# A change to a kernel

A Trainium2 kernel in raw Bass. Each change is traced through the code before it is run; then its result is given, and at the end why.

## The inputs

From the reference program:

~~~python
kernel_name = 'mk_decoder_postln_d1_seqx_r4_9ede7a'
~~~

The reference program's inputs, by name, type and shape:

~~~text
x: float32 [4, 512, 512]
fside_BxS2xS2_0: float32 [4, 512, 512]
ctx_1024: float32 [4, 512, 256]
L0_attn_Wq: float32 [512, 512]
L0_attn_bq: float32 [512]
L0_attn_Wk: float32 [512, 512]
L0_attn_bk: float32 [512]
L0_attn_Wv: float32 [512, 512]
L0_attn_bv: float32 [512]
L0_attn_Wg: float32 [512, 512]
L0_attn_bg: float32 [512]
L0_attn_Wo: float32 [512, 512]
L0_attn_bo: float32 [512]
L0_ffn_gate_w: float32 [8, 512]
L0_ffn_w1: float32 [1408, 512]
L0_ffn_w3: float32 [1408, 512]
L0_ffn_w2: float32 [512, 1408]
L0_ffn_a1: float32 [8, 16, 512]
L0_ffn_b1: float32 [8, 1408, 16]
L0_ffn_a3: float32 [8, 16, 512]
L0_ffn_b3: float32 [8, 1408, 16]
L0_ffn_a2: float32 [8, 16, 1408]
L0_ffn_b2: float32 [8, 512, 16]
~~~

## The kernel

This version passes the check below. Parts that the changes do not touch are left out, as marked.

~~~python
from contextlib import ExitStack
import concourse.bass as bass
from concourse import mybir
F32 = mybir.dt.float32
F32R = mybir.dt.float32r
BF16 = mybir.dt.bfloat16
ALU = mybir.AluOpType
ACT = mybir.ActivationFunctionType
AX = mybir.AxisListType
P = 128
B = 4
T = 512
D = 512
# ... lines 14 to 17 left out
KT = D // P
# ... lines 19 to 22 left out
LN_EPS = 1e-5
DEN_EPS = 1e-6
Q_EPS = 1e-6
# ... lines 26 to 31 stand in the diff
R = 16
LORA_SCALE = 2.0
NU = 2 * P + E
UP = 2 * D + 2 * P
DOWN = P + D
FAR = -3.0e38
N_TILES = B * FT
RING = 4
# ... lines 40 to 46 stand in the diff
    if b == 0 and (f, late) in ((5, 1), (6, 0)):
        return f - 5
    step = 2 * (f - (5 if b == 1 else 7)) + late
    return step if b + 1 < B and (2 if b == 0 else 0) <= step <= 7 else None
# ... lines 51 to 59 stand in the diff
               (WB0, WB0 + 1, UM0, UM0 + 1), (UM0 + 2, UM0 + 3))
def ring_order():
    early, beside = [], []
    def attention(b, t, *items):
        early.extend(("a", b, t, item) for item in items)
    def expert(e, which, *items):
        early.extend(("e", e, which, item) for item in items)
    def prepared(*items):
        early.extend(("p", 0, 0, item) for item in items)
    attention(0, 0, PQ, PK, PV, PG)
    attention(0, 1, PQ, PK)
    for b in range(B):
        for t in range(TT):
# ... lines 73 to 75 left out
            if b and t == 1:
                expert(b - 1, 0, RS, SS)
# ... lines 78 to 81 left out
            if b and t == 3:
                expert(b - 1, 1, RS, SS)
            if not last and (b, t) != (0, 0):
                attention(nb, nt, PK)
            if b and t == 2:
                expert(b - 1, 0, SW, WT0, WT1)
# ... lines 88 to 93 left out
            if b and t == 1:
                expert(b - 1, 0, XT0, XT1)
            if b and t == 3 and not last:
                expert(b - 1, 1, XT0)
            if b and t == 2:
                expert(b - 1, 0, *OX)
            attention(b, t, AT)
# ... lines 101 to 112 stand in the diff
    prepared(UM0, UM0 + 1, MT, UM0 + 2, UM0 + 3, WB0, WB0 + 1)
    for n in range(N_TILES):
        b, f = divmod(n, FT)
        for late in range(2):
            e, which, items = expert_beside(b, f, late) or (0, 0, ())
            beside.extend(("e", e, which, item) for item in items)
            step = prepare_phase(b, f, late)
            if step is not None:
                beside.extend(("p", b + 1, 0, item) for item in PHASE_ITEMS[step])
    return early, beside
def ring_places():
    early, beside = ring_order()
    places, count = {}, [0] * RING
    for banks, items in ((RING, early), (2, beside)):
        for n, item in enumerate(items):
            assert item not in places
            places[item] = n % banks, count[n % banks]
# ... lines 130 to 134 left out
def slot(b, t, item):
    k, before = PLACES["a", b, t, item]
    return k, before, before + 1
def expert_slot(e, which, item):
    k, before = PLACES["e", e, which, item]
    return k, before, before + 1
def aux_slot(b, item):
    return PLACES["p", b, 0, item]
def down_pieces():
    at = {}
    for b in range(B):
        first = b * FT
# ... lines 147 to 160 left out
def need(engine, semaphore, count):
    if count > 0:
        engine.wait_ge(semaphore, count)
# ... lines 164 to 167 left out
def moments(dve, stats, part, mean, var_eps, wait):
    dve.tensor_tensor(part[:, :, 0:2], stats[:, :, 1:3], stats[:, :, 4:6], ALU.add)
    wait(dve.tensor_tensor(part[:, :, 2], stats[:, :, 1], stats[:, :, 4], ALU.subtract))
    dve.tensor_scalar(mean, part[:, :, 0], 0.5, None, ALU.mult)
    dve.tensor_scalar(part[:, :, 3], part[:, :, 1], 1.0 / D, LN_EPS, ALU.mult, ALU.add)
    wait(dve.scalar_tensor_tensor(part[:, :, 4], part[:, :, 2], 0.25, part[:, :, 2], ALU.mult, ALU.mult))
    return dve.tensor_tensor(var_eps, part[:, :, 3], part[:, :, 4], ALU.add)
# ... lines 175 to 184 left out
class Region:
    def __init__(self, nc, start, size):
        self.nc, self.at, self.end = nc, start, start + size
    def take(self, name, shape, dtype=F32):
        size = 2 if dtype == BF16 else 4
        for extent in shape[1:]:
            size *= extent
        size = -(-size // 32) * 32
        assert self.at + size <= self.end, (name, self.at, size, self.end)
        tensor = self.nc.alloc_sbuf_tensor_at(name, shape, dtype, offset=self.at)
        self.at += size
        return tensor
def decoder_layer(nc, a, out):
# ... lines 198 to 203 stand in the diff
            return ctx.enter_context(nc.semaphore(name))
        def sems(name):
            return [sem(name + "1"), sem(name + "2")]
# ... lines 207 to 211 left out
        def over(size):
            first = region(size)
            return first, Region(nc, first.at, size)
        small = region(23200)
        ident = small.take("ident", [P, P])
        ident16 = small.take("ident16", [P, P], BF16)
        a_hi = small.take("a_hi", [P, KT, NU], F32R)
        a_lo = small.take("a_lo", [P, KT, NU], F32R)
        act_in = small.take("act_in", [P, TT, D // 2])
        x3_even = small.take("x3_even", [P, TT, D])
        bias_part = small.take("bias_part", [P, 2])
        stats = small.take("stats", [P, TT, 6])
        part = small.take("part", [P, TT, 5])
# ... lines 225 to 231 stand in the diff
        inverse = small.take("inverse", [P, 2, TT])
        e_stats = stats
        e_part = small.take("e_part", [P, TT, 5])
        e_mean = small.take("e_mean", [P, TT])
        e_rstd = small.take("e_rstd", [P, 3, TT])
        e_shift = e_mean
        desc = small.take("desc", [P, E])
        weight = small.take("weight", [P, 2, TT])
        before, odd = over(57344)
        x1 = before.take("x1", [P, TT, D])
        w_raw = before.take("w_raw", [P, KT, D])
# ... lines 243 to 249 stand in the diff
        qwT = before.take("qwT", [P, KT, D], BF16)
        fT_hi_odd = odd.take("fT_hi_odd", [P, KT, T], F32R)
# ... lines 252 to 262 left out
        before, after = over(16384)
# ... lines 264 to 266 left out
        before, after = over(16384)
# ... lines 268 to 270 left out
        before, after = over(32768)
# ... lines 272 to 277 left out
        before, after = over(16384)
# ... lines 279 to 291 left out
        before, after = over(16384)
# ... lines 293 to 301 left out
        before, after = over(16384)
# ... lines 303 to 309 left out
        before, after = over(8192)
# ... lines 311 to 315 left out
        before, after = over(23552)
# ... lines 317 to 343 left out
        def expert_tokens(e, i, which):
            if i:
                return w_raw
            return act_in if which else (x_tok if e == B - 1 else x1)
# ... lines 348 to 351 left out
        ring = [ctx.enter_context(nc.psum_tensor(f"ring{i}", [P, 512], F32)) for i in range(RING)]
# ... lines 353 to 358 left out
        w_loaded = [[sem(f"w_loaded{i}_{c}") for c in range(KT)] for i in range(5)]
# ... lines 360 to 364 left out
        xT_loaded = sems("xT_loaded")
# ... lines 366 to 368 left out
        filled = [sem(f"filled{i}") for i in range(RING)]
        drained = [sem(f"drained{i}") for i in range(RING)]
# ... lines 371 to 388 left out
        std_ready = sem("std_ready")
        rstd_ready = sem("rstd_ready")
# ... lines 391 to 397 stand in the diff
        s_ready = sems("s_ready")
        x_scaled = sems("x_scaled")
        w_scaled = sems("w_scaled")
        scale_ready = sems("scale_ready")
        shifted = sems("shifted")
        q_ready = sems("q_ready")
# ... lines 404 to 465 left out
        def passed(engine, semaphores, *item):
# ... lines 467 to 470 left out
        def _(sp):
# ... lines 472 to 474 left out
            for i in range(5):
                for c in range(KT):
                    if i >= 3:
                        sp.wait_ge(w_lo_ready, KT * (i - 3) + c + 1)
                    sp.dma_start(staging[i % 3][:, c, :], wT[i][bass.ts(c, P), :]).then_inc(w_loaded[i][c], 16)
# ... lines 480 to 482 left out
            def load_w(e, which):
                C = CHANNELS[which]
# ... lines 485 to 490 left out
                sp.dma_start(w_raw[:, :, 0:C], (w1, w2)[which][bass.ts(e, D), :]
                             .rearrange("(t p) d -> p t d", p=P)).then_inc(ew_loaded[which], 16)
# ... lines 493 to 509 left out
            def load_x3(b):
# ... lines 511 to 518 left out
                sp.dma_start(x3[b % 2][:, :, :], x2_dram[bass.ts(b, T), :].rearrange("(t p) d -> p t d", p=P))\
# ... lines 520 to 527 left out
            def load_b2():
                for item in (XC0 + 2, XC0 + 3):
                    passed(sp, filled, "p", 1, 0, item)
# ... lines 531 to 542 left out
                sp.dma_start(down_raw[:, n % 2, :], stream_down[n % FT, :, :]).then_inc(down_loaded[n % 2], 16)
            def store_out(b):
                for h in range(2):
# ... lines 546 to 551 stand in the diff
                if b:
# ... lines 553 to 558 stand in the diff
                    if b:
                        store_x2(b - 1)
# ... lines 561 to 597 left out
        def _(pool):
            for s in range(2):
                pool.memset(v_ext[:, s, :, DK:E1], 1.0).then_inc(v_ones_ready, 1)
            def split(b, t):
                need(pool, xhi_ready, tile_no(b, t))
                pool.tensor_tensor(xT_lo[:, t % 2, :, :], xT_raw[:, t % 2, :, :],
                                   xT_hi[:, t % 2, :, :].bitcast(F32), ALU.subtract).then_inc(xlo_ready, 1)
            def rotate(b, t):
                sin = ropes[:, 1, t, :].rearrange("p (two i) -> p two i", two=2).unsqueeze(1)\
                    .to_broadcast([P, H, 2, DK // 2])
                for i, item in enumerate((PQ, PK)):
                    k, _, done = slot(b, t, item)
                    pool.wait_ge(drained[k], done)
                    if not (tile_no(b, t) == 1):
                        need(pool, feat_ready, 2 * (tile_no(b, t) - 1) - 1 + i)
                    q4 = qk[:, bass.ts(i, D)].rearrange("p (h two i) -> p h two i", i=DK // 2, two=2)
                    b4 = rot_b[:, bass.ts(i, D)].rearrange("p (h two i) -> p h two i", i=DK // 2, two=2)
                    pool.tensor_tensor(b4, q4[:, :, ::-1, :], sin, ALU.mult).then_inc(rot_b_ready, 1)
                    if i == 0:
                        pool.tensor_tensor(rot_a[:, 0:D].rearrange("p (h i) -> p h i", i=DK),
                                           qk[:, 0:D].rearrange("p (h i) -> p h i", i=DK),
                                           ropes[:, 0, t, :].unsqueeze(1).to_broadcast([P, H, DK]), ALU.mult)\
                            .then_inc(rot_a_ready, 1)
            def residual(b, t):
                if t == 0:
                    pool.wait_ge(x_loaded, b * 16 + 16)
                pool.tensor_tensor(x_tok[:, t, :], x_tok[:, t, :], bo_bc[:, :], ALU.add).then_inc(xres_ready, 1)
            def scale_weights(e, which):
                C = CHANNELS[which]
                passed(pool, drained, "e", e, which, SS)
                pool.tensor_tensor(scaled(e, 1, which), w_raw[:, :, 0:C],
                                   rows[:, 1, 0:C].unsqueeze(1).to_broadcast([P, TT, C]),
                                   ALU.mult).then_inc(w_scaled[which], 1)
            def expert_residual(e, t):
                passed(pool, drained, "e", e, 1, OX[t])
# ... lines 633 to 648 left out
            def adapter_rows(b):
                pool.wait_ge(coef_ready, 2 * b + 2)
                if b == 1:
                    passed(pool, filled, "e", B - 1, 0, WT1)
                if b == B - 1:
                    passed(pool, filled, "e", B - 1, 1, WT0)
# ... lines 655 to 669 left out
            for b in range(B):
                for t in range(TT):
                    which, odd_tile = divmod(t, 2)
# ... lines 673 to 713 left out
        def _(act):
            for dst, src in ((bias_part[:, :], a["bias_parts"]), (att[:, :], a["bias_rows"]),
                             (gate[:, :], a["bias_pick"]), (ident[:, :], a["ident"]), (mask[:, :], a["head_mask"]),
                             (ropes[:, :, :, :], rope), (bo_bc[:, :], bo), (desc[:, :], a["descending"])):
                act.dma_start(dst, src).then_inc(consts_loaded, 16)
            def x_hi(b, t):
                need(act, xT_loaded[t % 2], 16 * (b * 2 + t // 2 + 1))
                if not (tile_no(b, t) <= 2):
                    k, _, done = slot(*ahead(b, t, -2), PG)
# ... lines 723 to 732 left out
            def qk_out(b, t, item):
                k, _, done = slot(b, t, item)
# ... lines 735 to 740 left out
            def v_out(b, t):
                k, _, done = slot(b, t, PV)
# ... lines 743 to 748 left out
            def gate_out(b, t):
                k, _, done = slot(b, t, PG)
# ... lines 751 to 754 left out
                act.activation(gate[:, :], ring[k][:, :], ACT.Tanh, scale=0.5).then_inc(drained[k], 1)
# ... lines 756 to 763 left out
            def qT_out(b, t):
                k, _, done = slot(b, t, QT)
# ... lines 766 to 769 left out
            def attT_hi(b, t):
                k, _, done = slot(b, t, AT)
                act.wait_ge(filled[k], done)
                if not (tile_no(b, t) == 1):
                    before = ahead(b, t, -1)
                    k_out, _, done = slot(*before, OUT)
# ... lines 776 to 778 left out
            def roots(e, which):
                kc = CHANNELS[which] // P
                act.wait_ge(ratio_ready[which], e + 1)
                act.activation(tiny[:, 2, 0:kc], tiny[:, 1, 0:kc], ACT.Sqrt).then_inc(root_ready[which], 1)
            def channel_rows(e, which):
                C = CHANNELS[which]
                for i, item in enumerate((RS, SS)):
                    k, _, done = expert_slot(e, which, item)
                    act.wait_ge(filled[k], done)
                    act.activation(rows[:, i, 0:C], ring[k][:, 0:C], ACT.Copy).then_inc(drained[k], 1)
# ... lines 789 to 797 left out
            def transposed_out(e, which, i):
                if (e, which) == (B - 1, 1):
                    act.wait_ge((hid_ready, z_masked)[i], (2 * 2 * FT, 4)[i])
                for j in range(CHANNELS[which] // P // 2):
                    k, _, done = expert_slot(e, which, ((XT0, XT1), (WT0, WT1))[i][j])
# ... lines 803 to 806 left out
            def scales_row(e, which):
                k, _, done = expert_slot(e, which, SW)
                act.wait_ge(filled[k], done)
                act.activation(rows[:, 0, :], ring[k][:, :], ACT.Copy).then_inc(drained[k], 1)
# ... lines 811 to 845 left out
            def x_high(b, pair):
# ... lines 847 to 854 left out
                for c in (2 * pair, 2 * pair + 1):
# ... lines 856 to 859 left out
                    act.activation(fT_hi[b % 2][:, c, :], ring[k][:, :], ACT.Copy).then_inc(fT_hi_ready, 1)
# ... lines 861 to 863 left out
            def rows_high(b, pair):
# ... lines 865 to 871 left out
                for a in (2 * pair, 2 * pair + 1):
                    k, before = aux_slot(b, UM0 + a)
                    act.wait_ge(filled[k], before + 1)
                    act.activation(umT_hi[b % 2][:, a, :], ring[k][:, :], ACT.Copy).then_inc(um_hi_ready, 1)
# ... lines 876 to 884 left out
            def weight_out(b, a):
# ... lines 886 to 889 left out
                act.activation(weightT[b % 2][:, a, :], ring[k][:, :], ACT.Copy).then_inc(drained[k], 1)
# ... lines 891 to 925 left out
            for b in range(B):
                for t in range(TT):
                    which, odd_tile = divmod(t, 2)
# ... lines 929 to 1054 left out
        def _(dve):
# ... lines 1056 to 1063 left out
            dve.tensor_copy(ident16[:, :], ident[:, :]).then_inc(ident16_ready, 1)
# ... lines 1065 to 1073 left out
            dve.scalar_tensor_tensor(bias_hl[:, :], att[:, :], bias_part[:, 1:2], feat[:, 0:D],
                                     ALU.mult, ALU.add).then_inc(bias_ready, 1)
            for i in (2, 3):
                weight_low(i)
            def rotated_sum(b, t, i):
# ... lines 1079 to 1081 left out
                if i:
                    k, _, done = slot(b, t, PK)
# ... lines 1084 to 1096 left out
            def mask_state(b, t, c):
                dve.wait_ge(s_updated, 2 * (tile_no(b, t) - 1) + c + 1)
                need(dve, num_ready, 2 * (tile_no(b, t) - 1))
                dve.tensor_tensor(s_bd[:, c, :, :].rearrange("p (a g) n -> p a g n", a=2),
                                  s_ps[:, :, 0:2 * GE].rearrange("p a (g n) -> p a g n", g=2),
                                  mask[:, :].unsqueeze(1).unsqueeze(1).to_broadcast([P, 2, 2, GE]),
                                  ALU.mult).then_inc(s_masked, 1)
            def attend(b, t):
                need(dve, num_ready, 2 * tile_no(b, t))
                n4 = n_ps[:, :, 0:2 * GE].rearrange("p a (h e) -> p a h e", e=E1)
                dve.tensor_scalar(rden[:, 0, :].rearrange("p (a h) -> p a h", a=2), n4[:, :, :, DK],
                                  DEN_EPS, 2.0, ALU.add, ALU.mult).then_inc(den_ready, 1)
                k, _, done = slot(b, t, PG)
                dve.wait_ge(drained[k], done)
                if not (tile_no(b, t) == 1):
                    before = ahead(b, t, -1)
                    k, _, done = slot(*before, AT)
                    dve.wait_ge(filled[k], done)
                for a in range(2):
                    half = bass.ts(a, D // 2)
                    dve.scalar_tensor_tensor(att[:, half].rearrange("p (h e) -> p h e", e=DK),
                                             gate[:, half].rearrange("p (h e) -> p h e", e=DK), 1.0,
                                             n4[:, a, :, 0:DK], ALU.add, ALU.mult).then_inc(gated, 1)
                need(dve, den_ready, tile_no(b, t))
                dve.reciprocal(rden[:, 1, :], rden[:, 0, :]).then_inc(rden_ready, 1)
                need(dve, rden_ready, tile_no(b, t))
                need(dve, gated, 2 * tile_no(b, t))
                att3 = att[:, :].rearrange("p (h e) -> p h e", e=DK)
                dve.tensor_tensor(att3, att3, rden[:, 1, :].unsqueeze(2).to_broadcast([P, H, DK]), ALU.mult)\
                    .then_inc(att_ready, 1)
            def attT_lo(b, t):
                k, _, _ = slot(b, t, AT)
                need(dve, att_hi_ready, tile_no(b, t))
                dve.tensor_tensor(att_lo[:, :, :], ring[k][:, :].rearrange("p (g t) -> p g t", g=KT),
                                  att_hi[:, :, :].bitcast(F32), ALU.subtract).then_inc(drained[k], 1)
            def add_residual(b, t):
                k, _, done = slot(b, t, OUT)
                dve.wait_ge(filled[k], done)
                need(dve, xres_ready, tile_no(b, t))
                dve.tensor_tensor(x_tok[:, t, :], ring[k][:, :], x_tok[:, t, :], ALU.add).then_inc(drained[k], 1)
                dve.wait_ge(drained[k], done)
                dve.bn_stats(stats[:, t, :], x_tok[:, t, :]).then_inc(stats_ready, 1)
            def waiter(semaphore, before):
                level = [0]
                def wait(ins):
                    level[0] += 1
# ... lines 1143 to 1149 stand in the diff
                    .then_inc(var_ready, 1)
            def normalise(b):
                dve.wait_ge(std_ready, b + 1)
                dve.reciprocal(rstd[:, 2, :], rstd[:, 1, :]).then_inc(rstd_ready, 1)
# ... lines 1154 to 1156 left out
                for t in range(TT):
                    dve.tensor_scalar((x_tok if b == B - 1 else x1)[:, t, :], x_tok[:, t, :], mean[:, t:t + 1],
# ... lines 1159 to 1191 stand in the diff
            def scale_tokens(e, which):
                C = CHANNELS[which]
                if which == 0 and e:
                    dve.wait_ge(x2_stored, 32 * e)
                passed(dve, drained, "e", e, which, RS)
                dve.tensor_tensor(scaled(e, 0, which), expert_tokens(e, 0, which)[:, :, 0:C],
                                  rows[:, 0, 0:C].unsqueeze(1).to_broadcast([P, TT, C]),
                                  ALU.mult).then_inc(x_scaled[which], 1)
            def quantise(e, which, i):
                row_scale(e, which, i)
# ... lines 1202 to 1208 stand in the diff
                dve.tensor_scalar(scale[:, i, :], row_max[:, i, :], Q_EPS, 1.0 / QMAX, ALU.max, ALU.mult)\
                    .then_inc(scale_ready[which], 1)
                dve.wait_ge(scale_ready[which], 2 * e + i + 1)
                link(dve.reciprocal(inverse[:, i, :], scale[:, i, :]))
            def round_rows(e, which, i):
                out = scaled(e, i, which)
                for t in range(TT):
                    dve.tensor_scalar(out[:, t, :], out[:, t, :], inverse[:, i, t:t + 1], ROUND,
                                      ALU.mult, ALU.add).then_inc(shifted[which], 1)
            def linear_out(e, which, tiles=range(TT)):
                passed(dve, drained, "e", e, which, SW)
                for t in tiles:
                    k, _, done = expert_slot(e, which, OX[t])
                    dve.wait_ge(filled[k], done)
                    dve.scalar_tensor_tensor(gu[:, t, :], ring[k][:, :], scale[:, 0, t:t + 1], rows[:, 0, :],
                                             ALU.mult, ALU.mult).then_inc(drained[k], 1)
            def activated(e):
                dve.wait_ge(silu_ready, e + 1)
                dve.tensor_tensor(act_in[:, :, :], sl[:, :, 0:D // 2], gu[:, :, D // 2:D], ALU.mult)\
# ... lines 1228 to 1236 left out
            def expert_shift(e):
                dve.wait_ge(e_std_ready, e + 1)
                dve.reciprocal(e_rstd[:, 2, :], e_rstd[:, 1, :]).then_inc(e_rstd_ready, 1)
                dve.wait_ge(e_rstd_ready, 2 * e + 1)
                dve.scalar_tensor_tensor(e_shift[:, :], e_mean[:, :], -1.0, e_rstd[:, 2, :],
                                         ALU.mult, ALU.mult).then_inc(e_rstd_ready, 1)
# ... lines 1243 to 1248 left out
            def adapters_out(b, pair):
                for t in (2 * pair, 2 * pair + 1):
# ... lines 1251 to 1254 left out
                    dve.tensor_copy(ax[:, t, :], ring[k][:, 0:NU]).then_inc(drained[k], 1)
# ... lines 1256 to 1264 left out
            def choose_first(b):
# ... lines 1266 to 1268 left out
                link = waiter(step_done, b * 12)
# ... lines 1270 to 1272 left out
            def choose_second(b):
                link = waiter(step_done, b * 12 + 6)
# ... lines 1275 to 1298 left out
            def token_weights(b):
# ... lines 1300 to 1305 left out
                dve.reciprocal(weight[:, 0, :], soft[:, 2, :]).then_inc(weight_ready, 1)
                dve.wait_ge(weight_ready, 3 * b + 2)
                dve.tensor_tensor(weight[:, 1, :], soft[:, 1, :], weight[:, 0, :], ALU.mult).then_inc(weight_ready, 1)
# ... lines 1309 to 1358 left out
            def normalise_out(b):
                dve.wait_ge(y_std_ready, b + 1)
                dve.reciprocal(y_rstd[:, 2, :], y_rstd[:, 1, :]).then_inc(y_rstd_ready, 1)
                dve.wait_ge(y_rstd_ready, b + 1)
                for t in range(TT):
                    dve.tensor_scalar(x3[b % 2][:, t, :], x3[b % 2][:, t, :], y_mean[:, t:t + 1], y_rstd[:, 2, t:t + 1],
                                      ALU.subtract, ALU.mult).then_inc(out_normed, 1)
# ... lines 1366 to 1373 left out
                .then_inc(a_lo_ready, 1)
            def section(b, t):
# ... lines 1376 to 1388 stand in the diff
                    scale_tokens(b - 1, 1)
                    quantise(b - 1, 1, 0)
                attend(b, t)
                rotated_sum(*following(b, t), 0)
                if expert and odd_tile:
# ... lines 1394 to 1399 left out
                if expert and t == 3:
                    round_rows(b - 1, 1, 1)
# ... lines 1402 to 1409 stand in the diff
                features(*following(b, t), 1)
                if expert and t == 0:
# ... lines 1412 to 1443 left out
                normalise(b)
            for b in range(B):
# ... lines 1446 to 1451 stand in the diff
                    normalise(b)
                    if b:
                        expert_shift(b - 1)
# ... lines 1455 to 1464 stand in the diff
                    expert_variance(B - 2)
                    channel_ratio(B - 1, 0)
# ... lines 1467 to 1484 left out
                if (b, f, late) == (0, 9, 1):
                    dve.wait_ge(b2_hi_ready, 1)
# ... lines 1487 to 1495 stand in the diff
                    channel_scale(B - 1, 1)
                if (b, f, late) == (2, 2, 1):
# ... lines 1498 to 1554 left out
        def _(pe):
            def project(b, t, item):
                k, free, _ = slot(b, t, item)
# ... lines 1558 to 1560 left out
                need(pe, drained[k], free)
                first = tile_no(b, t) == 1
# ... lines 1563 to 1574 left out
            def q_transposed(b, t):
                k, free, _ = slot(b, t, QT)
                need(pe, feat_ready, 2 * tile_no(b, t) - 1)
                need(pe, drained[k], free)
# ... lines 1579 to 1581 left out
            def update_state(b, t, c):
                if c == 0:
                    k, _, done = slot(b, t, PV)
# ... lines 1585 to 1588 left out
                for g in range(NG):
                    first = t == 0 and c == 0 and g % 2 == 0
                    last = pe.matmul(s_ps[:, g // 2, (g % 2) * GE:(g % 2 + 1) * GE],
                                     feat[rows_c, D + g * P:D + (g + 1) * P],
                                     v_ext[rows_c, t % 2, g * GH:(g + 1) * GH, :].rearrange("p h e -> p (h e)"),
                                     start=first, stop=True, skip_group_check=True)
                last.then_inc(s_updated, 1)
            def numerators(b, t):
                need(pe, s_masked, 2 * tile_no(b, t))
                k, _, done = slot(b, t, QT)
                pe.wait_ge(drained[k], done)
                need(pe, gated, 2 * (tile_no(b, t) - 1))
                need(pe, den_ready, tile_no(b, t) - 1)
# ... lines 1602 to 1608 left out
            def att_transposed(b, t):
                k, free, _ = slot(b, t, AT)
                need(pe, att_ready, tile_no(b, t))
                need(pe, drained[k], free)
                for g in range(NG):
                    last = pe.transpose(ring[k][:, bass.ts(g, P)], att[:, bass.ts(g, P)], ident[:, :])
                last.then_inc(filled[k], 1)
            def output(b, t):
                k, free, _ = slot(b, t, OUT)
                k_at, _, done = slot(b, t, AT)
                pe.wait_ge(drained[k_at], done)
                need(pe, drained[k], free)
                for c in range(KT):
                    if tile_no(b, t) == 1:
                        pe.wait_ge(w_lo_ready, KT * 4 + c + 1)
                    last = matmul_split(pe, ring[k][:, :], att_hi[:, c, :], att_lo[:, c, :],
# ... lines 1625 to 1637 stand in the diff
                    k, free, _ = expert_slot(e, which, item)
                    pe.wait_ge(s_ready[which], e + 1)
                    need(pe, drained[k], free)
                    for c in range(C // P):
                        last = pe.transpose(ring[k][:, bass.ts(c, P)],
                                            tiny[:, 3 - i, c:c + 1].to_broadcast([P, P]), ident[:, :])
                    last.then_inc(filled[k], 1)
            def transposed(e, which, i):
                pairs = CHANNELS[which] // P // 2
                for j in range(pairs):
                    pe.wait_ge(q_ready[which], (2 * e + i) * pairs + j + 1)
                    k, free, _ = expert_slot(e, which, ((XT0, XT1), (WT0, WT1))[i][j])
                    need(pe, drained[k], free)
                    half = ring[k][:, :].bitcast(BF16).rearrange("p (c t m) -> p c t m", c=2, t=TT)
                    for c in range(2):
                        for t in range(TT):
                            last = pe.transpose(half[:, c, t, :], q[i][:, t, bass.ts(2 * j + c, P)],
                                                ident16[:, :])
                    last.then_inc(filled[k], 1)
            def weight_scales(e, which):
                k, free, _ = expert_slot(e, which, SW)
                pe.wait_ge(scale_ready[which], 2 * e + 2)
                need(pe, drained[k], free)
                for c in range(KT):
                    last = pe.transpose(ring[k][:, bass.ts(c, P)], scale[:, 1, c:c + 1].to_broadcast([P, P]),
                                        ident[:, :])
                last.then_inc(filled[k], 1)
            def linear(e, which, tiles=range(TT)):
                kc = CHANNELS[which] // P
                for items in ((XT0, XT1), (WT0, WT1)):
                    for j in range(kc // 2):
                        passed(pe, drained, "e", e, which, items[j])
                for t in tiles:
                    k, free, _ = expert_slot(e, which, OX[t])
                    need(pe, drained[k], free)
# ... lines 1673 to 1814 left out
            def section(b, t):
                which, odd_tile = divmod(t, 2)
# ... lines 1817 to 1930 left out
def host_arrays(inputs):
# ... lines 1932 to 1941 left out
    rows_of = {c: halves if c in "qk" else np.arange(D) for c in "qkvgo"}
    mask = np.zeros((P, GH, E1), np.float32)
    for j in range(GH):
        mask[j * DK:(j + 1) * DK, j] = 1.0
    bias_rows = np.zeros((P, D), np.float32)
    bias_parts = np.zeros((P, 2), np.float32)
    bias_pick = np.zeros((P, 4, P), np.float32)
    for i, c in enumerate("qkvg"):
        for r in range(2):
            bias_rows[32 * i + r] = inputs[f"L0_attn_b{c}"][rows_of[c]]
            bias_parts[32 * i + r, r] = 1.0
            bias_pick[32 * i + r, i] = 1.0
    ffn = {k[7:]: np.asarray(v) for k, v in inputs.items() if k.startswith("L0_ffn")}
    stream_up = np.empty((FT, P, UP), np.float32)
    stream_down = np.empty((FT, P, DOWN), np.float32)
    for i, w in enumerate(("w1", "w3")):
        stream_up[:, :, i * D:(i + 1) * D] = ffn[w].reshape(FT, P, KT, P).transpose(0, 3, 2, 1).reshape(FT, P, D)
    for i, w in enumerate(("b1", "b3")):
        stream_up[:, :, 2 * D + i * P:2 * D + (i + 1) * P] = \
            ffn[w].transpose(0, 2, 1).reshape(P, FT, P).transpose(1, 0, 2)
    stream_down[:, :, 0:P] = ffn["a2"].reshape(P, FT, P).transpose(1, 2, 0)
    stream_down[:, :, P:] = ffn["w2"].T.reshape(FT, P, D)
    return dict(
        stream_up=stream_up, stream_down=stream_down,
        a13g=np.concatenate([ffn["a1"].reshape(P, D), ffn["a3"].reshape(P, D), ffn["gate_w"]]).T.copy(),
        b2T=np.ascontiguousarray(ffn["b2"].transpose(0, 2, 1).reshape(P, D)),
        descending=np.ascontiguousarray(np.broadcast_to(np.arange(E, 0, -1, dtype=np.float32), (P, E))),
        xT=np.ascontiguousarray(x.T), x=x,
        wT=np.stack([inputs[f"L0_attn_W{c}"][rows_of[c]].T for c in "qkvgo"]),
        bias_rows=bias_rows, bias_parts=bias_parts, bias_pick=bias_pick.reshape(P, 4 * P),
# ... lines 1972 to 1977 stand in the diff
    from concourse.bass_utils import run_bass_kernel_spmd
    nc = bacc.Bacc("TRN2", target_bir_lowering=False, num_devices=1, dynamic_dma_scratch_size=2048)
    arrays = host_arrays(inputs)
# ... lines 1981 to 1985 left out
    return r.results[0]["out"].reshape(B, T, D)
~~~

## The check

Each version is built for the chip and then run in the instruction-level simulator with its race detector on. The run must end, and the outputs must be finite and agree with the reference within bounds. A version can fail by a data race, a semaphore race, a deadlock, NaN or inf, wrong values, a read of memory that it has not written, or a refusal by the build. The simulator fills memory that was never written with NaN and refuses most reads of bytes that still belong to an earlier tile.

## Change 1, to the kernel above

~~~diff
--- before.py
+++ after.py
@@ -26,6 +26,7 @@
 QMAX = 127.0
 ROUND = 1.5 * 2.0 ** 23
 CHANNELS = (D, D // 2)
+CHUNKS = (D // P, D // 2 // P)
 F = 1408
 FT = F // P
 E = 8
@@ -40,7 +41,7 @@
 CONSTS = 16 * 8
 LAST = (B - 1, TT - 1)
 QT, PQ, PK, PV, AT, PG, OUT = ("qT", "q", "k", "v", "attT", "gate", "out")
-MX, MW, RS, SS, XT0, XT1, SW, WT0, WT1 = ("amax_x", "amax_w", "1/s", "s", "xT0", "xT1", "w_scale", "wT0", "wT1")
+MX, RS, SS, XT0, XT1, SW, WT0, WT1 = ("amax_x", "1/s", "s", "xT0", "xT1", "w_scale", "wT0", "wT1")
 OX = tuple(f"out{t}" for t in range(TT))
 XC0, U0, UM0, MT, WB0 = 0, 4, 8, 12, 13
 def prepare_phase(b, f, late):
@@ -51,9 +52,9 @@
 def expert_beside(b, f, late):
     return {
         (0, 0, 0): (2, 1, (SW, WT0)), (0, 0, 1): (2, 1, OX[:2]), (0, 1, 0): (2, 1, OX[2:]),
-        (0, 1, 1): (3, 0, (MX, MW)), (0, 2, 1): (3, 0, (RS, SS)), (0, 5, 0): (3, 0, (XT0, XT1)),
+        (0, 1, 1): (3, 0, (MX,)), (0, 2, 1): (3, 0, (RS, SS)), (0, 5, 0): (3, 0, (XT0, XT1)),
         (0, 6, 0): (3, 0, (SW,)), (0, 6, 1): (3, 0, (WT0, WT1)), (0, 7, 0): (3, 0, OX[:2]), (0, 7, 1): (3, 0, OX[2:]),
-        (2, 1, 0): (3, 1, (MX, MW)), (2, 2, 0): (3, 1, (RS, SS)), (2, 3, 1): (3, 1, (XT0,)),
+        (2, 1, 0): (3, 1, (MX,)), (2, 2, 0): (3, 1, (RS, SS)), (2, 3, 1): (3, 1, (XT0,)),
         (2, 4, 0): (3, 1, (SW, WT0)), (2, 4, 1): (3, 1, OX[:2]), (2, 5, 0): (3, 1, OX[2:]),
     }.get((b, f, late))
 PHASE_ITEMS = ((XC0, XC0 + 1), (XC0 + 2, XC0 + 3), (U0, U0 + 1), (U0 + 2, U0 + 3), (), (MT,),
@@ -101,12 +102,12 @@
             if not last:
                 attention(nb, nt, PG)
             if b and t == 0:
-                expert(b - 1, 0, MX, MW)
+                expert(b - 1, 0, MX)
             attention(b, t, OUT)
             if (b, t) == (B - 1, TT - 2):
                 prepared(XC0 + 2, XC0 + 3)
             if b and t == 2:
-                expert(b - 1, 1, MX, MW)
+                expert(b - 1, 1, MX)
             if b and t == 3 and not last:
                 expert(b - 1, 1, SW, WT0, *OX)
     expert(B - 2, 1, XT0)
@@ -198,6 +199,7 @@
     x2_dram = nc.dram_tensor("x2_scratch", (B * T, D), F32, kind="Internal").ap()
     x1_dram = nc.dram_tensor("x1_scratch", (T, D), F32, kind="Internal").ap()
     xT, x, wT, rope, bo, w1, w2 = (a[name] for name in ("xT", "x", "wT", "rope", "bo", "w1", "w2"))
+    w1T, w2T = a["w1T"], a["w2T"]
     stream_up, stream_down, out_dram = a["stream_up"], a["stream_down"], out
     with ExitStack() as ctx:
         def sem(name):
@@ -225,7 +227,7 @@
         mean = small.take("mean", [P, TT])
         rstd = small.take("rstd", [P, 3, TT])
         rden = small.take("rden", [P, 2, H])
-        amax = small.take("amax", [P, 2, KT])
+        amax = small.take("amax", [P, KT])
         tiny = small.take("tiny", [P, 4, KT])
         row_max = small.take("row_max", [P, 2, TT])
         scale = small.take("scale", [P, 2, TT])
@@ -243,7 +245,9 @@
         qx = before.take("qx", [P, TT, D], BF16)
         qw = before.take("qw", [P, TT, D], BF16)
         scaled_x = before.take("scaled_x", [P, TT, D])
-        top = before.take("top", [P, 2, D])
+        top = before.take("top", [P, D])
+        top_w = before.take("top_w", [P, B, sum(CHUNKS)])
+        inv_top_w = before.take("inv_top_w", [P, B, sum(CHUNKS)])
         rows = before.take("rows", [P, 2, D])
         scaled_w = before.take("scaled_w", [P, TT, D])
         qxT = before.take("qxT", [P, KT, T], BF16)
@@ -391,7 +395,9 @@
         normed = sem("normed")
         ew_loaded = sems("ew_loaded")
         x_top_ready = sems("x_top_ready")
-        w_top_ready = sems("w_top_ready")
+        columns_loaded = [sem(f"columns_loaded{j}") for j in range(B + B // 2)]
+        columns_done = sem("columns_done")
+        floored = sem("floored")
         small_done = sem("small_done")
         ratio_ready = sems("ratio_ready")
         root_ready = sems("root_ready")
@@ -546,6 +552,16 @@
                     sp.wait_ge(out_normed, b * TT + 2 * h + 2)
                     sp.dma_start(out_dram[bass.ds(b * T + h * 2 * P, 2 * P), :].rearrange("(t p) d -> p t d", p=P),
                                  x3[b % 2][:, 2 * h:2 * h + 2, :]).then_inc(out_stored, 16)
+            def load_columns(j):
+                if j < B:
+                    if j:
+                        sp.wait_ge(columns_done, j)
+                    dst, part = scaled_w[:, :, :], w1T[bass.ts(j, D), :]
+                else:
+                    if j > B:
+                        sp.wait_ge(columns_done, j)
+                    dst, part = scaled_x[:, :, :], w2T[bass.ts(j - B, D), :]
+                sp.dma_start(dst, part.rearrange("(c p) o -> p c o", p=P)).then_inc(columns_loaded[j], 16)
             for b in range(B):
                 if b == B - 1:
                     load_x2(0)
@@ -553,6 +569,9 @@
                     load_w(b - 1, 1)
                 if b < B - 1:
                     load_w(b, 0)
+                    if b == 0:
+                        for j in range(B + B // 2):
+                            load_columns(j)
                     sp.wait_ge(normed, b * TT + TT)
                     sp.dma_start(x_tok[:, :, :], x[bass.ts(b + 1, T), :]
                                  .rearrange("(t p) d -> p t d", p=P)).then_inc(x_loaded, 16)
@@ -1143,7 +1162,7 @@
                     ins.then_inc(semaphore, 1)
                     need(dve, semaphore, before + level[0])
                 return wait
-            LINKED = 7
+            LINKED = 5
             def variance(b):
                 dve.wait_ge(stats_ready, b * TT + TT)
                 moments(dve, stats, part, mean[:, :], rstd[:, 0, :], waiter(moment_ready, b * 2))\
@@ -1159,33 +1178,45 @@
                                       rstd[:, 2, t:t + 1], ALU.subtract, ALU.mult).then_inc(normed, 1)
             def linked(e, which, first):
                 return waiter(small_done, (e * 2 + which) * LINKED + first)
-            def channel_top(e, which, i):
+            def weight_columns(j):
+                dve.wait_ge(columns_loaded[j], 16)
+                if j < B:
+                    dve.tensor_reduce(top_w[:, j, 0:CHUNKS[0]], scaled_w[:, :, :], AX.X, ALU.max,
+                                      apply_absolute_value=True).then_inc(columns_done, 1)
+                else:
+                    e = 2 * (j - B)
+                    dve.tensor_reduce(top_w[:, e:e + 2, CHUNKS[0]:], scaled_x[:, :, :]
+                                      .rearrange("p (e c) o -> p e c o", e=2), AX.X, ALU.max,
+                                      apply_absolute_value=True).then_inc(columns_done, 1)
+            def inverse_columns():
+                dve.wait_ge(columns_done, B + B // 2)
+                dve.tensor_scalar(top_w[:, :, :], top_w[:, :, :], Q_EPS, None, ALU.max).then_inc(floored, 1)
+                dve.wait_ge(floored, 1)
+                dve.reciprocal(inv_top_w[:, :, :], top_w[:, :, :]).then_inc(floored, 1)
+            def channel_top(e, which):
                 C = CHANNELS[which]
-                if i == 0 and which == 0:
+                if which == 0:
                     dve.wait_ge(normed, e * TT + TT)
                 if (e, which) == (B - 1, 1):
                     for i_h in range(2):
                         dve.wait_ge(h_ready[i_h], 2 * 2 * FT)
-                if i == 1:
-                    dve.wait_ge(ew_loaded[which], 16 * e + 16)
-                dve.tensor_reduce(top[:, i, 0:C], expert_tokens(e, i, which)[:, :, 0:C].rearrange("p t c -> p c t"),
-                                  AX.X, ALU.max, apply_absolute_value=True).then_inc((x_top_ready, w_top_ready)[i][which], 1)
+                dve.tensor_reduce(top[:, 0:C], expert_tokens(e, 0, which)[:, :, 0:C].rearrange("p t c -> p c t"),
+                                  AX.X, ALU.max, apply_absolute_value=True).then_inc(x_top_ready[which], 1)
             def channel_ratio(e, which):
-                C, kc = CHANNELS[which], CHANNELS[which] // P
-                link = linked(e, which, 0)
-                for i, item in enumerate((MX, MW)):
-                    k, _, done = expert_slot(e, which, item)
-                    dve.wait_ge(filled[k], done)
-                    dve.tensor_reduce(amax[:, i, 0:kc], ring[k][:, 0:C].rearrange("p (c t) -> p c t", t=P),
-                                      AX.X, ALU.max).then_inc(drained[k], 1)
-                    dve.wait_ge(drained[k], done)
-                link(dve.tensor_scalar(amax[:, :, 0:kc], amax[:, :, 0:kc], Q_EPS, None, ALU.max))
-                link(dve.reciprocal(tiny[:, 0, 0:kc], amax[:, 1, 0:kc]))
-                dve.tensor_tensor(tiny[:, 1, 0:kc], amax[:, 0, 0:kc], tiny[:, 0, 0:kc], ALU.mult)\
+                C, kc = CHANNELS[which], CHUNKS[which]
+                first = CHUNKS[0] * which
+                k, _, done = expert_slot(e, which, MX)
+                dve.wait_ge(filled[k], done)
+                dve.tensor_reduce(amax[:, 0:kc], ring[k][:, 0:C].rearrange("p (c t) -> p c t", t=P),
+                                  AX.X, ALU.max).then_inc(drained[k], 1)
+                dve.wait_ge(drained[k], done)
+                dve.wait_ge(floored, 2)
+                dve.scalar_tensor_tensor(tiny[:, 1, 0:kc], amax[:, 0:kc], Q_EPS,
+                                         inv_top_w[:, e, first:first + kc], ALU.max, ALU.mult)\
                     .then_inc(ratio_ready[which], 1)
             def channel_scale(e, which):
                 kc = CHANNELS[which] // P
-                link = linked(e, which, 2)
+                link = linked(e, which, 0)
                 dve.wait_ge(root_ready[which], e + 1)
                 link(dve.tensor_scalar(tiny[:, 2, 0:kc], tiny[:, 2, 0:kc], Q_EPS, None, ALU.max))
                 dve.reciprocal(tiny[:, 3, 0:kc], tiny[:, 2, 0:kc]).then_inc(s_ready[which], 1)
@@ -1202,7 +1233,7 @@
                 round_rows(e, which, i)
             def row_scale(e, which, i):
                 out = scaled(e, i, which)
-                link = linked(e, which, 3 + 2 * i)
+                link = linked(e, which, 1 + 2 * i)
                 dve.wait_ge((x_scaled, w_scaled)[i][which], e + 1)
                 link(dve.tensor_reduce(row_max[:, i, :], out, AX.X, ALU.max,
                                        apply_absolute_value=True))
@@ -1376,13 +1407,15 @@
                 which, odd_tile = divmod(t, 2)
                 expert = b > 0
                 if expert and t == 0:
-                    channel_top(b - 1, 0, 0)
+                    channel_top(b - 1, 0)
                 if expert and t == 1:
                     scale_tokens(b - 1, 0)
                     row_scale(b - 1, 0, 0)
                 mask_state(b, t, 1)
-                if expert and t == 0:
-                    channel_top(b - 1, 0, 1)
+                if b == 0:
+                    weight_columns(t)
+                if b == 0 and odd_tile:
+                    weight_columns(B + which)
                 if expert and t == 1:
                     round_rows(b - 1, 0, 0)
                 if expert and t == 3:
@@ -1402,8 +1435,7 @@
                 rotated_sum(*following(b, t), 1)
                 if expert and t == 2:
                     activated(b - 1)
-                    channel_top(b - 1, 1, 0)
-                    channel_top(b - 1, 1, 1)
+                    channel_top(b - 1, 1)
                 if expert and t == 0:
                     channel_ratio(b - 1, 0)
                 features(*following(b, t), 0)
@@ -1446,6 +1478,8 @@
                 for t in range(TT):
                     if (b, t) != LAST:
                         section(b, t)
+                if b == 0:
+                    inverse_columns()
                 if b < B - 1:
                     if b:
                         expert_variance(b - 1)
@@ -1455,10 +1489,9 @@
             last_section(*LAST)
             def beside(b, f, late):
                 if (b, f, late) == (0, 0, 0):
-                    channel_top(B - 1, 0, 0)
+                    channel_top(B - 1, 0)
                 if (b, f, late) == (0, 0, 1):
                     linear_out(B - 2, 1, range(0, 2))
-                    channel_top(B - 1, 0, 1)
                 if (b, f, late) == (0, 1, 0):
                     linear_out(B - 2, 1, range(2, 4))
                 if (b, f, late) == (0, 1, 1):
@@ -1487,9 +1520,7 @@
                     dve.tensor_tensor(b2_lo[:, :], b2_raw, b2_hi[:, :].bitcast(F32), ALU.subtract)\
                         .then_inc(b2_lo_ready, 1)
                 if (b, f, late) == (2, 0, 0):
-                    channel_top(B - 1, 1, 0)
-                if (b, f, late) == (2, 0, 1):
-                    channel_top(B - 1, 1, 1)
+                    channel_top(B - 1, 1)
                 if (b, f, late) == (2, 1, 0):
                     channel_ratio(B - 1, 1)
                 if (b, f, late) == (2, 1, 1):
@@ -1625,13 +1656,12 @@
                                         w_hi[4][:, c, :], w_lo[4][:, c, :], c == 0, c == KT - 1)
                 last.then_inc(filled[k], 1)
             def maxima(e, which):
-                for i, item in enumerate((MX, MW)):
-                    k, free, _ = expert_slot(e, which, item)
-                    pe.wait_ge((x_top_ready, w_top_ready)[i][which], e + 1)
-                    need(pe, drained[k], free)
-                    for c in range(CHANNELS[which] // P):
-                        last = pe.transpose(ring[k][:, bass.ts(c, P)], top[:, i, bass.ts(c, P)], ident[:, :])
-                    last.then_inc(filled[k], 1)
+                k, free, _ = expert_slot(e, which, MX)
+                pe.wait_ge(x_top_ready[which], e + 1)
+                need(pe, drained[k], free)
+                for c in range(CHUNKS[which]):
+                    last = pe.transpose(ring[k][:, bass.ts(c, P)], top[:, bass.ts(c, P)], ident[:, :])
+                last.then_inc(filled[k], 1)
             def channel_rows(e, which):
                 C = CHANNELS[which]
                 for i, item in enumerate((RS, SS)):
@@ -1972,6 +2002,8 @@
         bo=np.ascontiguousarray(np.broadcast_to(inputs["L0_attn_bo"], (P, D))),
         w1=np.ascontiguousarray(inputs["fside_BxS2xS2_0"].reshape(B * D, D)),
         w2=np.ascontiguousarray(inputs["ctx_1024"].reshape(B * D, D // 2)),
+        w1T=np.ascontiguousarray(inputs["fside_BxS2xS2_0"].transpose(0, 2, 1).reshape(B * D, D)),
+        w2T=np.ascontiguousarray(inputs["ctx_1024"].transpose(0, 2, 1).reshape(B * D // 2, D)),
         rope=rope, head_mask=mask.reshape(P, GE), ident=np.eye(P, dtype=np.float32))
 def kernel(**inputs):
     import concourse.bacc as bacc
~~~

### Trace

1. The hunks, in order.
   - `CHUNKS = (4, 2)` is new.
   - `MW` is removed from the item names, `expert_beside` and `ring_order`, so the PSUM ring places are renumbered.
   - DRAM inputs `w1T` and `w2T` are new.
   - `amax` becomes [P, 4].
   - `top` becomes [P, 512]. `top_w` and `inv_top_w`, each [P, 4, 6], are new in region `before`. `rows`, `scaled_w`, `qxT` and `qwT` shift down.
   - Semaphores: `w_top_ready` is replaced by `columns_loaded[0..5]`, `columns_done` and `floored`.
   - SP: `load_columns(j)` is called for j = 0..5 after `load_w(0, 0)`.
   - DVE: `LINKED` goes from 7 to 5. `weight_columns` and `inverse_columns` are new. `channel_top`, `channel_ratio`, `channel_scale` and `row_scale` are edited.
   - DVE `section`: `weight_columns` calls in batch 0. `inverse_columns` after batch 0. Calls in `beside` are trimmed.
   - PE: `maxima` transposes only `MX`.
   - Host: `w1T` and `w2T` are added.

2. Items. Is `MW` still looked up anywhere in the printed code? `maxima` and `channel_ratio` now use `MX` only, and both order lists drop `MW`. `ring_places` derives bank and count from the new lists, so each fill and drain count follows. `expert_slot(e, which, MX)` gives one fill by PE and one drain by DVE. The printed users are consistent with that. PE's own section order is left out.

3. Space in `before` (57344 bytes).
   - Old: x1 8192, w_raw 8192, qx 4096, qw 4096, scaled_x 8192, top 4096, rows 4096, scaled_w 8192, qxT 4096, qwT 4096. The sum is 57344.
   - New: top 2048, plus 96 and 96 for the two [P, 4, 6] tensors (24 fp32 = 96 bytes, already a multiple of 32). The sum is 57344 − 2048 + 192 = 55488, which fits.
   - `inv_top_w` lies at 34912..35008. Region `odd` covers the same bytes and holds `fT_hi_odd` at 0..8192. The other takes from `odd` are among the lines left out, so whether one overwrites `inv_top_w` before its last read at `(2, 1, 0)` cannot be decided here.

4. Linked counts. `channel_scale` links once, starting at 0. `row_scale` starts at 1 + 2·i and links twice, once for the reduce and once for the reciprocal, giving 2 and 3 for i = 0, 4 and 5 for i = 1. The total is 5, equal to `LINKED`. The old total of 7 had two further links in `channel_ratio`, both removed. The counts agree.

5. Operands.
   - `weight_columns(j)` for j < 4 reduces `scaled_w` [P, 4, 512] along X into `top_w[:, j, 0:4]`, shape [P, 4].
   - For j = 4, 5 it reads [P, 2, 2, 512] into `top_w[:, e:e+2, 4:6]`, shape [P, 2, 2].
   - Host `w2T` has B·256 rows, so `bass.ts(j - B, 512)` takes two experts of two chunks each. This matches the `(e c)` split.
   - Transposed row c·128 + p is channel c·128 + p, the same layout as `amax` after the PE transpose.
   - The new `scalar_tensor_tensor` computes max(amax, Q_EPS)·(1/max(w, Q_EPS)), which is the old ratio.
   - All these tensors are in SBUF and read by VectorE. Nothing here is illegal in the printed forms.

6. Same-engine order in the new chain. `inverse_columns` waits `columns_done` ≥ 6, floors, waits `floored` ≥ 1, then takes the reciprocal. `channel_ratio` waits `floored` ≥ 2. The Trainium skill's VectorE page says the drain alone does not make a same-engine read after write safe. Each dependent pair here carries its semaphore wait, so that concern closes.

7. The SP side of the new loads, by hand. A single loop issues j = 0, 1, 2, 3, 4, 5 in order on SP:
   - j = 0: `if j:` is false, so no wait. Load into `scaled_w`, `columns_loaded[0]` += 16.
   - j = 1: `sp.wait_ge(columns_done, 1)`, then load into `scaled_w`.
   - j = 2: wait `columns_done` ≥ 2, then load.
   - j = 3: wait `columns_done` ≥ 3, then load.
   - j = 4: `if j > B` is 4 > 4, false, so no wait of its own. Load into `scaled_x`, `columns_loaded[4]` += 16. SP reaches it only after passing the wait of j = 3.
   - j = 5: wait `columns_done` ≥ 5.

   The thresholds suit a consumer that takes the parts in the order 0, 1, 2, 3, 4, 5.

8. The DVE side, by hand. In `section(0, t)`, `which, odd_tile = divmod(t, 2)`, followed by
   `if b == 0: weight_columns(t)` and `if b == 0 and odd_tile: weight_columns(B + which)`.
   - t = 0: which 0, odd_tile 0, so `weight_columns(0)`.
   - t = 1: which 0, odd_tile 1, so `weight_columns(1)`, then `weight_columns(4)`.
   - t = 2: `weight_columns(2)`.
   - t = 3: which 1, odd_tile 1, so `weight_columns(3)`, then `weight_columns(5)`.

   DVE therefore takes them in the order 0, 1, 4, 2, 3, 5.

9. Do the two orders meet? `columns_done` starts at 0.
   - Part 0 lands and DVE reduces it: `columns_done` = 1. SP passes j = 1.
   - Part 1 lands and DVE reduces it: `columns_done` = 2. SP passes j = 2 and issues that load, then stands at j = 3 on `sp.wait_ge(columns_done, 3)`.
   - DVE is now in `weight_columns(4)` at `dve.wait_ge(columns_loaded[4], 16)`. Only `load_columns(4)` raises `columns_loaded[4]`, and it sits behind j = 3 in SP's stream.
   - `columns_done` is raised only inside `weight_columns`, on DVE. The next increment is the reduce behind the wait on which DVE stands.

   SP waits for DVE's third reduce, and DVE's third reduce waits for SP's fifth load.

10. Could anything else break the cycle? `load_columns` is called only in the loop under `if b == 0:`. Each engine runs its own instruction stream in program order, so SP cannot pass its wait to reach j = 4, and DVE cannot skip to `weight_columns(2)`, whose data has landed. `section(0, 1)` is always run, since `LAST` is (3, 3). Raw semaphores are written by hand here, so no scheduler reorders the calls. The cycle is independent of timing.

11. Remaining places, briefly. Is `scaled_x` or `scaled_w` overwritten while still being reduced? `scaled_w` reloads are gated by `columns_done`. The expert's `scale_weights` on Pool follows `drained` of `SS`, which depends on `channel_ratio` and so on `floored`. Whether the initial weight staging shares these bytes lies in lines left out.

12. Weighing. The possible overlay of `inv_top_w` by `odd` would act much later, in batch 2 of the FFN, and depends on unseen takes. The cycle in steps 7 to 10 occurs in batch 0, tile 1, on every schedule: DVE stopped on `columns_loaded[4]` with `columns_done` at 2, SP stopped on `columns_done` ≥ 3. The other engines then starve behind DVE. The forecast is a hang.

Verdict before the run: it deadlocks (chance of passing: 2 in 100).

### Result

The version deadlocked.

~~~text
DeadlockException: Deadlock detected!
simulate(): machine quiescent with 9 timeline(s) still parked — deadlock:
  Core 0: DVE waits for SP, SP waits for DVE.
  Core 0: DVE is stuck at I-2917 (TensorReduce, kernel.py:1188): columns_loaded4 (Sem168) is 0 and must be >= 16. SP I-210 (DMACopy, kernel.py:564) would add 16, but comes 1 instruction after I-209, where SP is stuck.
  Core 0: SP is stuck at I-209 (DMACopy, kernel.py:564): columns_done (Sem170) is 2 and must be >= 3. DVE I-2917 (TensorReduce, kernel.py:1188) would add 1, but DVE is stuck at it; 3 more instructions would add to it.
  Core 0: PE is stuck at I-5635 (EventSemaphore, just before kernel.py:1645): att_ready (Sem151) is 1 and must be >= 2. DVE I-2928 (TensorTensor, kernel.py:1144) would add 1, but comes 7 instructions after I-2917, where DVE is stuck; 14 more instructions would add to it.
  Core 0: PL is stuck at I-508 (TensorTensor, kernel.py:622): xhi_ready (Sem129) is 3 and must be >= 4. ACT I-1194 (Activation, kernel.py:743) would add 1, but comes 10 instructions after I-1177, where ACT is stuck; 12 more instructions would add to it.
  Core 0: ACT is stuck at I-1177 (EventSemaphore, just before kernel.py:796): filled3 (Sem134) is 3 and must be >= 4. PE I-5639 (Matmult, kernel.py:1645) would add 1, but comes 4 instructions after I-5635, where PE is stuck; 42 more instru
~~~

## Trying a fix

Steps 7 to 10 found this fault: DVE is stuck with `columns_loaded4` at 0, needing 16, while SP is stuck with `columns_done` at 2, needing 3. A repair must give both streams one order; moving DVE's reductions keeps every SP threshold correct.

~~~diff
--- before.py
+++ after.py
@@ -1415,6 +1415,7 @@
                 if b == 0:
                     weight_columns(t)
-                if b == 0 and odd_tile:
-                    weight_columns(B + which)
+                if b == 0 and t == TT - 1:
+                    for j in range(B, B + B // 2):
+                        weight_columns(j)
                 if expert and t == 1:
                     round_rows(b - 1, 0, 0)
~~~

DVE now reduces parts 0 to 5 in SP's order, so each `columns_done` threshold names the reduction that frees its destination, and the total stays 6. `inverse_columns` still follows all six. The cycle is gone. The remaining risk is that of step 3: `inv_top_w` must survive in `before` until `(2, 1, 0)`, while batch 1 of the FFN likely fills `odd` over it. That could show as a refused read or a race and keeps the chance below even. Chance of passing: 38 in 100.

The patched version failed with a data race.

~~~text
RaceCondition: Single-core race (core 0)
READ(w_raw_72) without proper synchronization with prior op WRITE(w_raw_72) that updates ew_loaded2 to 16, but this READ only waited on ew_loaded2 >= 0. The prior op is SDMA packets on HWDGE queue of SP (qSPDynamicHW) engines 0,1,2,3,4,5,6,7,8,9,10,11,12,13,14,15 (#32 on engine 0).
Prior Instruction I-216 :  SP DMACopy wait:S[w_scaled1]>=1 out=[dt.float32@w_raw_72_set:[[2048, 128], [512, 4], [1, 256]]] in=[dt.float32@in_w2_set:[[256, 128], [32768, 4], [1, 256]]] queue=qSPDynamicHW mode=Copy oob_is_err=True cce_op=AluOpType.bypass single_packet=False ant_dge_precooked=True  update:S[ew_loaded2]+=16
[cut]
~~~

### A second try, on top of the first

The first fault is gone: all parts are reduced, and a fault it hid now shows. The message names a READ of `w_raw` that waited on `ew_loaded2 >= 0` after SP's I-216 raised it to 16; the reader's own line is cut. The printed reader of `w_raw` is Pool's `scale_weights`, which waits only for `drained` of `SS`. Change 1 deleted `dve.wait_ge(ew_loaded[which], 16 * e + 16)` from `channel_top`, and Pool had inherited that order through DVE. A repair must restore that wait before the read; Pool is now the consumer. Two lifetime risks are mended with it: `odd` likely overwrites `inv_top_w` before `channel_ratio(B - 1, 1)`, and the shorter `top` moved the later tensors 1856 bytes down against `odd`.

~~~diff
--- before.py
+++ after.py
@@ -228,5 +228,5 @@
         rstd = small.take("rstd", [P, 3, TT])
         rden = small.take("rden", [P, 2, H])
-        amax = small.take("amax", [P, KT])
+        amax = small.take("amax", [P, 2, KT])
         tiny = small.take("tiny", [P, 4, KT])
         row_max = small.take("row_max", [P, 2, TT])
@@ -249,4 +249,5 @@
         top_w = before.take("top_w", [P, B, sum(CHUNKS)])
         inv_top_w = before.take("inv_top_w", [P, B, sum(CHUNKS)])
+        before.take("top_spare", [P, 464])
         rows = before.take("rows", [P, 2, D])
         scaled_w = before.take("scaled_w", [P, TT, D])
@@ -645,4 +646,5 @@
                 C = CHANNELS[which]
                 passed(pool, drained, "e", e, which, SS)
+                pool.wait_ge(ew_loaded[which], 16 * e + 16)
                 pool.tensor_tensor(scaled(e, 1, which), w_raw[:, :, 0:C],
                                    rows[:, 1, 0:C].unsqueeze(1).to_broadcast([P, TT, C]),
@@ -1194,4 +1196,5 @@
                 dve.wait_ge(floored, 1)
                 dve.reciprocal(inv_top_w[:, :, :], top_w[:, :, :]).then_inc(floored, 1)
+                dve.reciprocal(amax[:, 1, 0:CHUNKS[1]], top_w[:, B - 1, CHUNKS[0]:]).then_inc(floored, 1)
             def channel_top(e, which):
                 C = CHANNELS[which]
@@ -1208,10 +1211,10 @@
                 k, _, done = expert_slot(e, which, MX)
                 dve.wait_ge(filled[k], done)
-                dve.tensor_reduce(amax[:, 0:kc], ring[k][:, 0:C].rearrange("p (c t) -> p c t", t=P),
+                dve.tensor_reduce(amax[:, 0, 0:kc], ring[k][:, 0:C].rearrange("p (c t) -> p c t", t=P),
                                   AX.X, ALU.max).then_inc(drained[k], 1)
                 dve.wait_ge(drained[k], done)
-                dve.wait_ge(floored, 2)
-                dve.scalar_tensor_tensor(tiny[:, 1, 0:kc], amax[:, 0:kc], Q_EPS,
-                                         inv_top_w[:, e, first:first + kc], ALU.max, ALU.mult)\
+                dve.wait_ge(floored, 3)
+                inv = amax[:, 1, 0:kc] if (e, which) == (B - 1, 1) else inv_top_w[:, e, first:first + kc]
+                dve.scalar_tensor_tensor(tiny[:, 1, 0:kc], amax[:, 0, 0:kc], Q_EPS, inv, ALU.max, ALU.mult)\
                     .then_inc(ratio_ready[which], 1)
             def channel_scale(e, which):
~~~

Pool now waits for the load it reads, and the next load into `w_raw` still follows `w_scaled`. `amax` takes 32 bytes as before, and its second row keeps the inverse used at `(2, 1, 0)`. The spare makes `before` exactly 57344 bytes, with `rows` and all later tensors at their old offsets. `floored` ends at 3. The remaining risk is another order that Pool or SP inherited through the deleted wait in a left-out line. Chance of passing: 72 in 100.

The patched version passed the check.

The run confirms both orders: DVE's reductions follow SP's loads, and Pool waits for the load it reads. The patched version was not run on a chip. Both faults are cured. The first try says that a repair must give both streams one order, which is stricter than needed: SP could also issue part 4 first, since that load has no wait of its own, if part 3 then waited for `columns_done` ≥ 4 in place of 3. The `amax` row and `top_spare` rest on a guess about `odd` in left-out lines, and no run tested them alone. The patch gives up reducing part 4 in tile 1: parts 3, 4 and 5 are now all reduced in tile 3.

## Why change 1 failed

The rule that decides the hang comes from the code and the Trainium skill's overview page: each engine runs its own instruction stream and meets the others only through semaphores. Before the change, SP had no column loads, so no wait of SP stood behind a reduction of these parts. A chip would hang as well, since no timing frees either wait (not run).

The second fault follows the rule on the Trainium skill's DMA page: the data of a DMA has landed once the full increment has arrived. Here Pool can wait for that count itself, or take an order inherited from an engine that waited for it. DVE's deleted reduction of `w_raw` had supplied it through the `MW` transpose, the channel scales and `drained` of `SS`. Without it that chain still ends at Pool but no longer starts at the load.

The trace in hindsight. The forecast was right. Steps 7 to 9 decided it, and they hold. Step 3 left the overlay of `inv_top_w` by `odd` open, resting on left-out lines; the runs do not settle it, since the patched version no longer depends on it for the last ratio. One omission: the trace did not list the removed `dve.wait_ge(ew_loaded[which], 16 * e + 16)`. The first try's run showed it as a race once the hang was gone.

To carry over. When a change adds a stream of loads whose issue waits for the consumer's progress, on one count or on several, write out the producer's issue order and the consumer's order side by side, and check every threshold against the consumer's order. For a removed block, also list the waits that went with it and the engines that relied on them.
